# A change to a kernel

A Trainium2 kernel in raw Bass. Each change is traced through the code before it is run; then its result is given, and at the end why.

## The inputs

From the reference program:

~~~python
kernel_name = 'mk_perceiver_d1_seqx_r2_ac9f15'
~~~

The reference program's inputs, by name, type and shape:

~~~text
x: float32 [1, 256, 2048]
ctx_4096: float32 [1, 25088, 2048]
L0_attn_Wq: float32 [2048, 64, 32]
L0_attn_bq: float32 [64, 32]
L0_attn_Wk: float32 [2048, 64, 8]
L0_attn_bk: float32 [64, 8]
L0_attn_Wv: float32 [2048, 64, 8]
L0_attn_bv: float32 [64, 8]
L0_ffn_W_base: float32 [2048, 2048]
L0_ffn_b_base: float32 [2048]
L0_ffn_W_gate: float32 [8, 2048]
L0_ffn_A: float32 [8, 16, 2048]
L0_ffn_B: float32 [8, 2048, 16]
~~~

## The kernel

This version passes the check below. Parts that the changes do not touch are left out, as marked.

~~~python
from contextlib import ExitStack
import concourse.bass as bass
from concourse import mybir
F32 = mybir.dt.float32
U32 = mybir.dt.uint32
ALU = mybir.AluOpType
ACT = mybir.ActivationFunctionType
AX = mybir.AxisListType
F32R = mybir.dt.float32r
BF16 = mybir.dt.bfloat16
P = 128
BANK = 512
LN_EPS = 1e-5
LOWEST = -3.0e38
RING = 2
X_RING = 4
PLAIN_BANK = 2
SCORE_BANK = 2
MID_BANK = 4
OUT_BANK = 6
def perceiver_block(nc, x, ctx, wq, bq, wk, bk, wv, bv, w_base, b_base, w_gate, lora_a, lora_b, out):
    _, TOK, DIM = x.shape
    KEYS = ctx.shape[1]
    DH, HEADS = bq.shape
    KVH = bk.shape[1]
    REP = HEADS // KVH
    EXPERTS, RANK, _ = lora_a.shape
    OUTF = w_base.shape[0]
    TT = TOK // P
    DC = DIM // P
    KB = 512
    KT = KB // P
    NB = KEYS // KB
    PIECES = 4
    QKC = DH * KVH
    ER = EXPERTS * RANK
    AG = ER + EXPERTS
    SCALE = 1.0 / float(DH) ** 0.5
    FB = OUTF // KB
    OCT = P // 8
    SQ = 32
    QR = P // SQ
    QF = DIM // QR
    RG = KB // SQ
    HALF = QF // 2
    CH = DC // 2
    RING_CH = 4
    RING_TR = 4
    AHEAD = 3
    assert TT == 2 and QKC == BANK and ER == P and NB * KB == KEYS and NB % 2 == 1 and DIM == PIECES * BANK
    X_GROUPS = TT * DC // 4
    G_X0 = 0
    G_PT = G_X0 + X_GROUPS
    G_X1 = G_PT + TT * NB
    G_A = G_X1 + X_GROUPS
    G_GATE = G_A + DC // 4
    G_X2 = G_GATE + 1
    X_START = (G_X0, G_X1, G_X2)
    H_V = 0
    H_B = H_V + 2 * TT
    H_ATT = H_B + DC // 4
    with ExitStack() as stack:
        def sem(name):
            return stack.enter_context(nc.semaphore(name))
        cursor = [(nc.sbuf_base + 63) // 64 * 64]
        def room(size):
            at = cursor[0]
            cursor[0] += (size + 31) // 32 * 32
            assert cursor[0] <= nc.sbuf_usable_end
            return at
        def put(at, name, shape, dt=F32):
            return nc.alloc_sbuf_tensor_at(name, shape, dt, offset=at)
        def sb(name, shape, dt=F32):
            size = 4
            for n in shape[1:]:
                size *= n
            return put(room(size), name, shape, dt)
        KIB = 1024
        at_raw = room(16 * KIB)
        at_quart = room(32 * KIB)
        at_hi = room(32 * KIB)
        at_lo = room(32 * KIB)
        at_chunk = room(16 * KIB)
        at_probs = room(22 * KIB)
        raw = put(at_raw, "raw", [P, 2, KT, BANK])
        quart = put(at_quart, "quart", [P, 2, RG, HALF])
        nat_hi = put(at_hi, "nat_hi", [P, PIECES, KT, BANK], F32R)
        nat_lo = put(at_lo, "nat_lo", [P, PIECES, KT, BANK], F32R)
        tr = sb("tr", [P, RING_TR, KB])
        ch_hi = put(at_chunk, "ch_hi", [P, RING_CH, KB], F32R)
        ch_lo = put(at_chunk + 8 * KIB, "ch_lo", [P, RING_CH, KB], F32R)
        probs = put(at_probs, "probs", [P, TT, KB])
# ... lines 93 to 95 left out
        wq_out = put(at_probs + 20 * KIB, "wq_out", [P, QKC])
# ... lines 97 to 99 left out
        ident = sb("ident", [P, P])
# ... lines 101 to 104 left out
        x_nat = put(at_chunk, "x_nat", [P, TT, DIM])
        qk_nat = put(at_chunk, "qk_nat", [P, 2, TT, 3, QKC], BF16)
        qk_rest = put(at_chunk + 12 * KIB, "qk_rest", [P, 2, QKC])
        v_dup = put(at_lo + 12 * KIB, "v_dup", [P, TT, KVH, 2, DH])
        q_t = put(at_raw, "q_t", [P, P, DH], BF16)
        k_t = put(at_probs, "k_t", [P, P, DH], BF16)
        x_hat2 = put(at_probs, "x_hat2", [P, TT, DIM])
        bias_kv = put(at_quart + 16 * KIB, "bias_kv", [P, 2 * QKC])
        a_nat = put(at_lo, "a_nat", [P, DIM])
        b_nat = put(at_quart + 24 * KIB, "b_nat", [P, DC, ER])
        v_t = put(at_hi + 18 * KIB, "v_t", [P, TT, P // 2, 2 * (KVH + 1)])
        att_e = put(at_hi + 28 * KIB, "att_e", [P, 2, BANK])
        att_t = put(at_lo, "att_t", [P, 4, 4, P])
        o_norm = put(at_lo + 8 * KIB, "o_norm", [P, KVH, P])
        b_t = put(at_lo + 12 * KIB, "b_t", [P, OUTF])
        late_rows = put(at_lo + 20 * KIB, "late_rows", [P, DIM])
        ag_hi = put(at_hi, "ag_hi", [P, DC, AG], F32R)
# ... lines 122 to 135 left out
        def late(name, shape, dt=F32):
            size = 4
            for n in shape[1:]:
                size *= n
            at = late_at[0]
            late_at[0] += (size + 31) // 32 * 32
            assert late_at[0] <= at_lo + 32 * KIB
            return put(at, name, shape, dt)
# ... lines 144 to 159 left out
        ps = stack.enter_context(nc.psum_tensor("ps", [P, 8, BANK], F32))
        qk_dram = nc.dram_tensor("qk_dram", (2, 3, KVH, TOK, DH), BF16)
        wq_dram = nc.dram_tensor("wq_dram", (DIM, QKC), F32)
# ... lines 163 to 165 left out
        bias_loaded = sem("bias_loaded")
# ... lines 167 to 174 left out
        group_done = sem("group_done")
        hi_drained = sem("hi_drained")
        lo_drained = sem("lo_drained")
        plain_done = sem("plain_done")
        plain_drained = sem("plain_drained")
        nat_hi_ready = sem("nat_hi_ready")
        nat_ready = [sem(f"nat_ready{j}") for j in range(PIECES)]
        chunk_transposed = sem("chunk_transposed")
        chunk_hi = sem("chunk_hi")
        chunk_split = sem("chunk_split")
# ... lines 185 to 200 left out
        qkv_done = sem("qkv_done")
# ... lines 202 to 207 left out
        qk_stored = sem("qk_stored")
        qk_back = sem("qk_back")
        a_loaded = sem("a_loaded")
        b_loaded = sem("b_loaded")
        gate_loaded = sem("gate_loaded")
# ... lines 213 to 236 left out
            def __init__(self, i, step):
                self.i, self.step, self.parity = i, step, (1 + step) % 2
                self.first = isinstance(i, int) and i < 0
                self.last = isinstance(i, int) and 2 * i + 1 + step == NB - 1
                self.over = isinstance(i, int) and 2 * i + 1 + step == NB
            def times(self, n, plus=0):
                if isinstance(self.i, int):
                    return n * (2 * self.i + 1 + self.step) + plus
                return self.i * (2 * n) + n * (1 + self.step) + plus
        def piece_of(v, by_tiles):
            return (v % PIECES, v // PIECES) if by_tiles else (v // TT, v % TT)
        def out_bank(v, by_tiles):
            return SCORE_BANK + v - PIECES if by_tiles and v >= PIECES else OUT_BANK + v % 2
        FIRST = Turn(-1, 1)
        PAIRS = (NB - 3) // 2
        REST = (Turn(PAIRS, 0), Turn(PAIRS, 1))
        def in_pairs(eng, work, start=0, end=PAIRS):
            with eng.Fori(start, end) as i:
                for step in range(2):
                    work(Turn(i, step))
        block = stack.enter_context(nc.Block())
        @block.sync
        def _(sp):
            def load_rows(j, src):
                sp.dma_start(raw[:, j % 2], src).then_inc(raw_loaded[j], 16)
            def ctx_rows(row0, j):
                return ctx[0, bass.ds(row0, KB), j * BANK:(j + 1) * BANK].rearrange("(t p) d -> p t d", p=P)
            def load_quarters(h, src):
                for a in range(QR):
                    sp.dma_start(quart[a * SQ:(a + 1) * SQ, h], src(a)).then_inc(quart_loaded[h], 16)
            def ctx_quarter(row0, h):
                return lambda a: ctx[0, bass.ds(row0, KB), a * QF + h * HALF:a * QF + (h + 1) * HALF].rearrange(
                    "(r j) x -> j r x", j=SQ)
            def load_in_chunks(to, src, a, done):
                sp.dma_start(to.rearrange("p (c a i) -> p a c i", a=QR, i=SQ)[:, a],
                             src[:, a * QF:(a + 1) * QF].rearrange("p (c i) -> p c i", i=SQ)).then_inc(done, 16)
# ... lines 273 to 278 left out
            def stream(turn, rows_src, quarter_src):
# ... lines 280 to 284 left out
                def second_half():
                    sp.wait_ge(chunk_transposed, turn.times(DC, DC))
                    load_quarters(1, quarter_src(1))
                if turn.first:
                    second_half()
                for j in range(2):
                    sp.wait_ge(nat_ready[j + 2], turn.times(1, 1))
                    load_rows(j, rows_src(j))
                if not turn.first and not turn.last:
                    second_half()
            def next_block(turn):
                row0 = turn.times(KB, KB)
                stream(turn, lambda j: ctx_rows(row0, j), lambda h: ctx_quarter(row0, h))
# ... lines 298 to 302 left out
            stream(REST[1], lambda j: wk_rows[:, 4 * j:4 * j + 4, :],
                   lambda h: (lambda a: w_quart[0, h, a]))
            sp.wait_ge(chunk_used, DC * NB)
            sp.dma_start(x_nat[:], x_dram).then_inc(x_again, 16)
            sp.wait_ge(chunk_transposed, DC * NB)
            for col, b_ in enumerate((bk, bv)):
                sp.dma_start(bias_kv[0:1, col * QKC:(col + 1) * QKC],
                             b_.rearrange("(a d) h -> a (d h)", a=1)).then_inc(bias_loaded, 16)
            for e in range(EXPERTS):
                sp.dma_start(b_nat[:, :, e * RANK:(e + 1) * RANK],
                             lora_b[e].rearrange("(o p) r -> p o r", p=P)).then_inc(b_loaded, 16)
            sp.wait_ge(wq_stored, 16 * DC)
            def store_qk(n, w):
                for t in range(TT):
                    sp.wait_ge(qk_split, TT * n + t + 1)
                    sp.dma_start(qk_dram[w, :, :, t * P:(t + 1) * P].rearrange("s g m d -> m (s g) d"),
                                 qk_nat[:, w, t].rearrange("p s (g d) -> p (s g) d", d=DH)).then_inc(qk_stored, 16)
                sp.wait_ge(qk_stored, TT * (n + 1) * 16)
            def heads_back(w, to, parts):
                for k, part in enumerate(parts):
                    for t in range(TT):
                        at = P // TT * t + KVH * k
                        sp.dma_start(to[at:at + KVH], qk_dram[w, part, :, t * P:(t + 1) * P]).then_inc(qk_back, 16)
            order = [(n, src, j) for n, src in enumerate((wk_rows, wq_rows, wv_rows)) for j in range(PIECES)]
            for n, src, j in order[2:]:
                if (n, j) == (2, 1):
                    store_qk(0, 1)
                    heads_back(1, k_t, K_PARTS)
                sp.wait_ge(nat_ready[(j + 2) % 4], NB + n + (j >= 2))
                load_rows(j, src[:, 4 * j:4 * j + 4, :])
            store_qk(1, 0)
            for j in range(PIECES):
                sp.wait_ge(nat_ready[j], NB + 3)
            heads_back(0, q_t, Q_PARTS)
            sp.wait_ge(qkv_done, 3 * TT)
            for a in range(QR):
                load_in_chunks(a_nat[:], lora_a.rearrange("e r d -> (e r) d"), a, a_loaded)
            for a in range(QR):
                load_in_chunks(late_rows[64:64 + EXPERTS, :], w_gate, a, gate_loaded)
            sp.dma_start(late_rows[32:33, :], b_base.rearrange("(a d) -> a d", a=1)).then_inc(gate_loaded, 16)
            sp.wait_ge(plain_done, H_ATT)
            for ob in range(FB):
                for h in range(2):
                    if ob:
                        sp.wait_ge(chunk_transposed, DC * (NB + ob - 1) + CH * (h + 1))
                    if ob or h:
                        load_quarters(h, lambda a: w_quart[ob, h, a])
            for i in range(FB * TT):
                ob, t = i // TT, i % TT
                sp.wait_ge(y_ready, i + 1)
                sp.dma_start(out_dram[:, t, ob * KB:(ob + 1) * KB], acc[:, t, ob * KB:(ob + 1) * KB]).then_inc(stored, 16)
            sp.wait_ge(stored, 16 * FB * TT)
        @block.gpsimd
        def _(pool):
            pool.memset(ident[:, :], 0.0).then_inc(consts_set, 1)
            pool.memset(ones[:, :], 1.0).then_inc(consts_set, 1)
            pool.iota(iota8[:, :], [[1, EXPERTS]], base=0, channel_multiplier=0,
# ... lines 360 to 367 left out
            def lo_piece(j, ready):
                pool.wait_ge(nat_hi_ready, ready)
                pool.tensor_tensor(nat_lo[:, j], raw[:, j % 2], nat_hi[:, j].bitcast(F32), ALU.subtract).then_inc(nat_ready[j], 1)
            def split_block(turn):
                for j in range(PIECES):
                    lo_piece(j, turn.times(PIECES, j + 1))
            split_block(FIRST)
            with pool.Fori(0, DC) as i:
# ... lines 376 to 385 left out
                pool.wait_ge(wq_half, i * 2 + 2)
                pool.tensor_tensor(wq_out[:], w4[:, :, 0], w4[:, :, 2], ALU.add).then_inc(wq_summed, 1)
                pool.wait_ge(wq_summed, i + 1)
                pool.dma_start(wq_dram[bass.ds(i * P, P)], wq_out[:]).then_inc(wq_stored, 16)
            in_pairs(pool, split_block, DC, PAIRS)
            for turn in REST:
                split_block(turn)
            for n in range(3):
                for j in range(PIECES):
                    lo_piece(j, (NB + n) * PIECES + j + 1)
            pool.wait_ge(wq_stored, 16 * DC)
            pool.wait_ge(qkv_done, 3 * TT)
            pool.memset(v_t[:, :, :, :], 0.0).then_inc(v_zeroed, 1)
            pool.wait_ge(v_zeroed, 1)
            for j in range(2):
                pool.memset(v_t[DH * j:DH * (j + 1), :, :, (KVH + 1) * j + KVH], 1.0).then_inc(v_zeroed, 1)
        @block.scalar
        def _(act):
            def bank4(bank):
                return ps[:, bank, :].rearrange("p (a m) -> p a m", a=4)
            def hi_group(g, bank, dst, src):
                act.wait_ge(group_done, g + 1)
                act.copy(dst, src).then_inc(hi_drained, 1)
            def plain_group(h, dst):
                act.wait_ge(plain_done, h + 1)
                act.copy(dst, bank4(PLAIN_BANK + h % 2)).then_inc(plain_drained, 1)
            def hi_x_tile(g0, tile):
                for k in range(tile * X_GROUPS // TT, (tile + 1) * X_GROUPS // TT):
                    hi_group(g0 + k, k % X_RING, xt_hi[:, (k % 4) * 4:(k % 4) * 4 + 4, (k // 4) * P:(k // 4 + 1) * P],
                             bank4(k % X_RING))
            def hi_chunk(number, c):
                act.wait_ge(chunk_transposed, number + 1)
                if not isinstance(number, int) or number >= RING_CH:
                    act.wait_ge(chunk_used, number + 1 - RING_CH)
                act.copy(ch_hi[:, c % RING_CH, :], tr[:, c % RING_TR, :]).then_inc(chunk_hi, 1)
            def hi_layer_norm(n, *between):
                for t in range(TT):
                    act.wait_ge(var_ready, TT * n + t + 1)
                    act.activation(std[:, t:t + 1], var_eps[:, t:t + 1], ACT.Sqrt).then_inc(std_ready, 1)
                    if between and t == 0:
                        between[0]()
                    hi_x_tile(X_START[n], t)
                    if between and t == 0:
                        between[1]()
            def hi_piece(j, loads, free, users):
                act.wait_ge(raw_loaded[j], loads)
                if users is not None:
                    act.wait_ge(users, free)
                act.copy(nat_hi[:, j], raw[:, j % 2]).then_inc(nat_hi_ready, 1)
            def softmax(turn):
                new, old = 1 - turn.parity, turn.parity
                for q in range(TT):
                    act.wait_ge(max_ready, turn.times(TT, q + 1 - TT))
                    act.activation(probs[:, q, :], ps[:, SCORE_BANK + TT * new + q, :], ACT.Exp,
                                   bias=neg_max[:, new, q:q + 1],
                                   accum_out=row_sum[:, q:q + 1]).then_inc(probs_ready, 1)
                    act.activation(alpha[:, q:q + 1], neg_max[:, old, q:q + 1], ACT.Exp,
                                   bias=neg_max[:, new, q:q + 1], scale=-1.0).then_inc(alpha_ready, 1)
            def probs_group(turn, q):
                hi_group(turn.times(TT, G_PT + q - TT), q, pt_hi[:, q], bank4(q))
            def row_piece(turn, j):
                hi_piece(j, turn.times(16, 16), turn.times(8, 2 * j + 2 - 8), None if turn.first else out_ready)
            ROWS = {10: (0, 1, 2), 11: (3,)}
            FIRST_ROWS = {4: (0,), 6: (1,), 11: (2,), 15: (3,)}
            def iteration(turn):
                if not turn.first:
                    softmax(turn)
                for c in range(RING_CH, DC if turn.last else DC + RING_CH):
                    hi_chunk(turn.times(DC, c), c)
                    if c in (5, 6) and not turn.first:
                        probs_group(turn, c - 5)
                    for j in (FIRST_ROWS if turn.first else ROWS).get(c, ()):
                        row_piece(turn, j)
# ... lines 459 to 469 left out
            def wk_pieces(*pieces):
                for j in pieces:
                    hi_piece(j, (NB + 1) * 16, 8 * (NB - 1) + PIECES + j + 1, out_ready)
# ... lines 473 to 476 left out
            def split_qk(n, w):
                for t in range(TT):
                    act.wait_ge(qkv_done, n * TT + t + 1)
                    act.copy(qk_nat[:, w, t, 0].rearrange("p (g d) -> p g d", g=KVH),
                             ps[:, QKV_BANKS[n] + t, :].rearrange("p (d g) -> p g d", g=KVH)).then_inc(qk_part1, 1)
                for t in range(TT):
                    act.wait_ge(qk_rested, n * TT + t + 1)
                    act.copy(qk_nat[:, w, t, 1], qk_rest[:, t]).then_inc(qk_part2, 1)
# ... lines 485 to 489 left out
            src = ps[:, QKV_BANKS[2], :].rearrange("p (d g) -> p g d", g=KVH)
            act.copy(v_dup[:, 0, :, 0, :], src).then_inc(v_copied[0], 1)
            act.copy(v_dup[:, 0, :, 1, :], src).then_inc(v_copied[0], 1)
            act.wait_ge(v_zeroed, 3)
            for k in range(2 * TT):
                t, half = k // 2, k % 2
                act.wait_ge(plain_done, H_V + k + 1)
                for j in range(2):
                    rows, col = slice(DH * j, DH * (j + 1)), (KVH + 1) * j + 4 * half
                    tokens = bank4(PLAIN_BANK + k % 2)[rows].rearrange("p g (m j) -> p g m j", j=2)[:, :, :, j]
                    last = act.copy(v_t[rows, t, :, col:col + 4].rearrange("p m g -> p g m"), tokens)
                    if j == 1:
                        last.then_inc(plain_drained, 1)
            for k in range(DC // 4):
                plain_group(H_B + k, b_t[:, 4 * k * P:(4 * k + 4) * P].rearrange("p (a m) -> p a m", a=4))
            for k in range(DC // 4):
                hi_group(G_A + k, 0, ag_hi[:, 4 * k:4 * k + 4, 0:ER], bank4((G_A + k) % RING))
            hi_group(G_GATE, 0, ag_hi[:, :, ER:AG], ps[:, G_GATE % RING, 0:DC * EXPERTS].rearrange("p (c n) -> p c n", c=DC))
            act.wait_ge(qk_stored, 4 * 16)
            for c in range(RING_CH):
                hi_chunk(DC * NB + c, c)
            for o in range(OCT + 1):
                if o < OCT:
                    act.wait_ge(att_shifted, o + 1)
                    act.activation(att_e[:, o % 2, :], att_e[:, o % 2, :], ACT.Exp, scale=SCALE).then_inc(att_exped, 1)
                if o >= 1:
                    if o - 1 >= 4:
                        act.wait_ge(att_out, o - 4)
                    plain_group(H_ATT + o - 1, att_t[:, (o - 1) % 4])
# ... lines 519 to 526 left out
        def _(dve):
            chain = [0]
            end = Turn(NB // 2, 0)
            def link(ins):
                chain[0] += 1
                ins.then_inc(dve_step, 1)
                dve.wait_ge(dve_step, chain[0])
            def bank4(bank):
                return ps[:, bank, :].rearrange("p (a m) -> p a m", a=4)
            def lo_group(g, dst, src, hi):
                dve.wait_ge(hi_drained, g + 1)
                dve.tensor_tensor(dst, src, hi.bitcast(F32), ALU.subtract).then_inc(lo_drained, 1)
            def lo_x_tile(g0, tile):
                for k in range(tile * X_GROUPS // TT, (tile + 1) * X_GROUPS // TT):
                    c, t = slice((k % 4) * 4, (k % 4) * 4 + 4), slice((k // 4) * P, (k // 4 + 1) * P)
                    lo_group(g0 + k, xt_lo[:, c, t], bank4(k % X_RING), xt_hi[:, c, t])
            def layer_norm(n, src, dst, before=None):
                def statistics(t):
                    if before is not None:
                        before(t)
                    for i in range(4):
                        last = dve.bn_stats(stats[:, t, i, :], src[:, t, i * 512:(i + 1) * 512])
                    link(last)
                    link(dve.bn_aggr(mean_var[:, t, :], stats[:, t].rearrange("p a b -> p (a b)")))
                    dve.tensor_scalar(var_eps[:, t:t + 1], mean_var[:, t, 1:2], LN_EPS, None, ALU.add).then_inc(var_ready, 1)
                def normalise(t):
                    inverse, other = ln_a[:, t:t + 1], ln_b[:, t:t + 1]
                    dve.wait_ge(std_ready, TT * n + t + 1)
                    link(dve.reciprocal(inverse, std[:, t:t + 1]))
                    link(dve.tensor_tensor(other, var_eps[:, t:t + 1], inverse, ALU.mult))
                    link(dve.tensor_tensor(inverse, other, std[:, t:t + 1], ALU.add))
                    link(dve.tensor_scalar(other, inverse, 0.5, None, ALU.mult))
                    link(dve.reciprocal(inverse, other))
                    to, from_ = dst[:, t, :], src[:, t, :]
                    if n != 1:
                        to = to.rearrange("p (c a i) -> p a c i", a=QR, i=SQ)
                        from_ = from_.rearrange("p (a c i) -> p a c i", a=QR, i=SQ)
                    dve.tensor_scalar(to, from_, mean_var[:, t, 0:1], inverse,
                                      ALU.subtract, ALU.mult).then_inc(xhat_ready, 1)
                statistics(0)
                normalise(0)
                if n == 1:
                    add_pieces(end, range(PIECES, 2 * PIECES))
                    lo_x_tile(X_START[n], 0)
                statistics(1)
                if n != 1:
                    lo_x_tile(X_START[n], 0)
                normalise(1)
                lo_x_tile(X_START[n], 1)
            layer_norm(0, x_in, x_hat0, lambda t: dve.wait_ge(x_loaded[t], 16))
            def transpose_chunk(number, c, blocks):
                if not isinstance(number, int) or number >= RING_TR:
                    dve.wait_ge(chunk_split, number + 1 - RING_TR)
                if c % CH == 0:
                    dve.wait_ge(quart_loaded[c // CH % 2], blocks)
                src = quart[:, c // CH % 2].rearrange("p r (c i) -> p c r i", i=SQ)[:, c % CH]
                dve.transpose(tr[:, c % RING_TR, :].rearrange("p (r i) -> p r i", i=SQ), src).then_inc(chunk_transposed, 1)
            def lo_chunk(number, c):
                dve.wait_ge(chunk_hi, number + 1)
                dve.tensor_tensor(ch_lo[:, c % RING_CH, :], tr[:, c % RING_TR, :], ch_hi[:, c % RING_CH, :].bitcast(F32),
                                  ALU.subtract).then_inc(chunk_split, 1)
            def first_chunks(number, blocks):
                for c in range(AHEAD):
                    transpose_chunk(number + c, c, blocks)
                for c in range(RING_CH):
                    lo_chunk(number + c, c)
                    transpose_chunk(number + c + AHEAD, c + AHEAD, blocks)
            first_chunks(0, 16 * QR)
            def maxima(turn):
                new, old = 1 - turn.parity, turn.parity
                dve.wait_ge(max_ready, turn.times(TT, -TT))
                for q in range(TT):
                    if q == 0:
                        dve.wait_ge(scores_ready, turn.times(1))
                    else:
                        dve.wait_ge(chunk_used, turn.times(DC))
                    dve.tensor_reduce(blk_max[:, q:q + 1], ps[:, SCORE_BANK + TT * new + q, :], AX.X, ALU.max,
                                      negate=True).then_inc(blkmax_ready, 1)
                    dve.wait_ge(blkmax_ready, turn.times(TT, q + 1 - TT))
                    dve.tensor_tensor(neg_max[:, new, q:q + 1], neg_max[:, old, q:q + 1],
                                      blk_max[:, q:q + 1], ALU.min).then_inc(max_ready, 1)
            def rescale(turn):
                dve.wait_ge(acc_updated, turn.times(8, 2 - 8))
                dve.wait_ge(denom_ready, turn.times(1, -1))
                dve.wait_ge(alpha_ready, turn.times(TT))
                dve.tensor_tensor(denom_s[:, :], denom[:, :], alpha[:, :], ALU.mult).then_inc(denom_scaled, 1)
                dve.wait_ge(denom_scaled, turn.times(1))
                dve.tensor_tensor(denom[:, :], denom_s[:, :], row_sum[:, :], ALU.add).then_inc(denom_ready, 1)
            def add_pieces(turn, vs):
                for v in vs:
                    dc, q = piece_of(v, turn.over)
                    piece = acc[:, q, dc * BANK:(dc + 1) * BANK]
                    dve.wait_ge(out_ready, turn.times(8, v + 1 - 8))
                    dve.scalar_tensor_tensor(piece, piece, alpha[:, q:q + 1], ps[:, out_bank(v, turn.over), :],
                                             ALU.mult, ALU.add).then_inc(acc_updated, 1)
            def probs_group(turn, q):
                lo_group(turn.times(TT, G_PT + q - TT), pt_lo[:, q], bank4(q), pt_hi[:, q])
# ... lines 624 to 626 left out
                def transposes(c):
                    for n in following[c]:
                        if n < DC or not turn.last:
                            transpose_chunk(turn.times(DC, n), n, turn.times(16 * QR, 16 * QR * (2 if n >= DC else 1)))
# ... lines 631 to 655 left out
            def x1_tile(t):
                if t == 0:
                    add_pieces(end, range(PIECES))
                dve.wait_ge(acc_updated, 8 * (NB - 1) + 2 + PIECES * (t + 1))
                if t == 0:
                    dve.wait_ge(denom_ready, NB)
                    link(dve.reciprocal(denom_s[:, :], denom[:, :]))
                    dve.wait_ge(x_again, 16)
                link(dve.scalar_tensor_tensor(acc[:, t, :], acc[:, t, :], denom_s[:, t:t + 1], x_nat[:, t, :],
                                              ALU.mult, ALU.add))
            layer_norm(1, acc, x_nat, x1_tile)
            for n, w in enumerate((1, 0)):
                for t in range(TT):
                    dve.wait_ge(qk_part1, TT * n + t + 1)
                    if n > 0:
                        dve.wait_ge(qk_split, TT * (n - 1) + t + 1)
                    dve.tensor_tensor(qk_rest[:, t].rearrange("p (g d) -> p g d", g=KVH),
                                      ps[:, QKV_BANKS[n] + t, :].rearrange("p (d g) -> p g d", g=KVH),
                                      qk_nat[:, w, t, 0].rearrange("p (g d) -> p g d", g=KVH),
                                      ALU.subtract).then_inc(qk_rested, 1)
                for t in range(TT):
                    dve.wait_ge(qk_part2, TT * n + t + 1)
                    dve.tensor_tensor(qk_nat[:, w, t, 2], qk_rest[:, t], qk_nat[:, w, t, 1],
                                      ALU.subtract).then_inc(qk_split, 1)
            dve.wait_ge(qkv_done, 3 * TT)
            src = ps[:, QKV_BANKS[2] + 1, :].rearrange("p (d g) -> p g d", g=KVH)
            dve.tensor_copy(v_dup[:, 1, :, 0, :], src).then_inc(v_copied[1], 1)
            dve.tensor_copy(v_dup[:, 1, :, 1, :], src).then_inc(v_copied[1], 1)
            for k in range(DC // 4):
                lo_group(G_A + k, ag_lo[:, 4 * k:4 * k + 4, 0:ER], bank4((G_A + k) % RING), ag_hi[:, 4 * k:4 * k + 4, 0:ER])
            lo_group(G_GATE, ag_lo[:, :, ER:AG], ps[:, G_GATE % RING, 0:DC * EXPERTS].rearrange("p (c n) -> p c n", c=DC),
                     ag_hi[:, :, ER:AG])
            dve.wait_ge(plain_done, H_V + 2 * TT)
            dve.wait_ge(qk_stored, 4 * 16)
            first_chunks(DC * NB, 16 * QR * (NB + 1))
            def att_norm(h):
                dve.wait_ge(att_out, 8 * (h + 1))
                for b in range(2):
                    o_ps = ps[:, OUT_BANK + b, 0:32 * (KVH + 1)].rearrange("p (m n) -> p m n", n=KVH + 1)
                    dve.reciprocal(att_rs[:, b, :], o_ps[:, :, KVH]).then_inc(att_recip, 1)
                for b in range(2):
                    o_ps = ps[:, OUT_BANK + b, 0:32 * (KVH + 1)].rearrange("p (o m n) -> p n o m", o=4, n=KVH + 1)
                    dve.wait_ge(att_recip, 2 * h + b + 1)
                    dst = o_norm[:, :, h * 64:(h + 1) * 64].rearrange("p g (o b m) -> p g o b m", o=4, b=2)[:, :, :, b]
                    factors = att_rs[:, b, :].rearrange("p (o m) -> p o m", o=4).unsqueeze(1).broadcast_to([P, KVH, 4, 8])
                    dve.tensor_tensor(dst, o_ps[:, 0:KVH], factors, ALU.mult).then_inc(att_normed, 1)
                dve.wait_ge(att_normed, 2 * h + 2)
            for o in range(OCT):
                dve.wait_ge(att_scores, o + 1)
                sc = ps[:, MID_BANK + o % 2, :].rearrange("p (m e) -> p m e", e=DH)
                dve.tensor_reduce(att_max[:, o % 2, :], sc, AX.X, ALU.max).then_inc(att_maxed, 1)
                dve.wait_ge(att_maxed, o + 1)
                if o >= 2:
                    dve.wait_ge(plain_done, H_ATT + o - 1)
                dve.tensor_tensor(att_e[:, o % 2, :].rearrange("p (m e) -> p m e", e=DH), sc,
                                  att_max[:, o % 2, :].unsqueeze(2).broadcast_to([P, 8, DH]),
                                  ALU.subtract).then_inc(att_shifted, 1)
                dve.wait_ge(att_shifted, o + 1)
                if o == 9:
                    att_norm(0)
            att_norm(1)
            def x2_tile(t):
                for half in range(2):
                    dve.wait_ge(att_back, half + 1)
                    dst = acc[:, t, :].rearrange("p (d g j) -> p d g j", g=KVH, j=REP)[:, :, 4 * half:4 * half + 4, :]
                    src = ps[:, MID_BANK + half, :].rearrange("p (g t d) -> p t d g", g=4, t=TT)[:, t]
                    last = dve.tensor_tensor(dst, dst, src.unsqueeze(3).broadcast_to([P, DH, 4, REP]), ALU.add)
                link(last)
# ... lines 724 to 766 left out
        def _(pe):
            def product(bank, a_hi, a_lo, b_hi, b_lo, start, stop=False):
                out_ = ps[:, bank, 0:b_hi.shape[-1]]
                pe.matmul(out_, a_hi, b_hi, start=start, stop=False)
                pe.matmul(out_, a_hi, b_lo, start=False, stop=False)
                return pe.matmul(out_, a_lo, b_hi, start=False, stop=stop)
            def group(g, bank, ins, back=RING):
                if not isinstance(g, int) or g >= back:
                    pe.wait_ge(lo_drained, g + 1 - back)
                for a, src in enumerate(ins):
                    last = pe.transpose(ps[:, bank, a * P:(a + 1) * P], src, ident[:, :])
                last.then_inc(group_done, 1)
            def x_groups(n, g0, src, tiles=range(TT)):
                for k in [k for k in range(X_GROUPS) if k // 4 in tiles]:
                    if k % 4 == 0:
                        pe.wait_ge(xhat_ready, TT * n + k // 4 + 1)
                    if k == 2 and n == 1:
                        pe.wait_ge(acc_updated, 8 * (NB - 1) + 2 + PIECES + 2)
                    if k == 2 and n == 2:
                        pe.wait_ge(plain_drained, H_ATT + OCT)
                    group(g0 + k, k % X_RING, back=k + 1 if k < X_RING else X_RING, ins=
                          [src[:, k // 4, ((k % 4) * 4 + a) * P:((k % 4) * 4 + a + 1) * P] for a in range(4)])
            def x_part(part, c, t):
                return part[:, c, t * P:(t + 1) * P]
            def plain_group(h, ins):
                if h >= 2:
                    pe.wait_ge(plain_drained, h - 1)
                for a, src in enumerate(ins):
                    last = pe.transpose(ps[:, PLAIN_BANK + h % 2, a * P:(a + 1) * P], src, ident[:, :])
                last.then_inc(plain_done, 1)
# ... lines 797 to 799 left out
            def chunk_scores(turn, c):
                pe.wait_ge(chunk_split, turn.times(DC, c + 1))
                for q in range(TT):
                    last = product(SCORE_BANK + TT * turn.parity + q, x_part(xt_hi, c, q), x_part(xt_lo, c, q),
                                   ch_hi[:, c % RING_CH, :], ch_lo[:, c % RING_CH, :], start=(c == 0), stop=(c == DC - 1))
                    if q == 0 and c == DC - 1:
                        last.then_inc(scores_ready, 1)
                last.then_inc(chunk_used, 1)
            def probs_group(turn, q):
                pe.wait_ge(probs_ready, turn.times(TT, q + 1 - TT))
                group(turn.times(TT, G_PT + q - TT), q, [probs[:, q, a * P:(a + 1) * P] for a in range(4)])
            def weighted_rows(turn):
                pe.wait_ge(lo_drained, turn.times(TT, G_PT))
                for v in range(TT * PIECES):
                    dc, q = piece_of(v, turn.over)
                    pe.wait_ge(nat_ready[dc], turn.times(1))
                    if not (turn.over and v >= PIECES):
                        pe.wait_ge(acc_updated, turn.times(8, v + 1 - 8))
                    for t in range(KT):
                        last = product(out_bank(v, turn.over), pt_hi[:, q, t, :], pt_lo[:, q, t, :],
                                       nat_hi[:, dc, t, :], nat_lo[:, dc, t, :], start=(t == 0), stop=(t == KT - 1))
                    last.then_inc(out_ready, 1)
            def iteration(turn):
                for c in range(DC):
                    chunk_scores(turn, c)
                    if c in (2, 3) and not turn.first:
                        probs_group(turn, c - 2)
                    if c == 6 and not turn.first:
                        weighted_rows(turn)
# ... lines 829 to 833 left out
            for q in range(TT):
                probs_group(end, q)
            weighted_rows(end)
            bias = (bias_kv[0:1, 0:QKC], wq_out[0:1, :], bias_kv[0:1, QKC:2 * QKC])
            def projection(n, c, t):
                last = product(QKV_BANKS[n] + t, x_part(xt_hi, c, t), x_part(xt_lo, c, t),
                               nat_hi[:, c // 4, c % 4, :], nat_lo[:, c // 4, c % 4, :],
                               start=False, stop=(c == DC - 1))
                if c == DC - 1:
                    last.then_inc(qkv_done, 1)
                elif c % 4 == 3 and t == TT - 1:
                    last.then_inc(w_used, 1)
            def projection_bias(n, t):
                pe.matmul(ps[:, QKV_BANKS[n] + t, :], ones[0:1, :], bias[n], start=True, stop=False)
            for t in range(TT):
                x_groups(1, G_X1, x_nat, tiles=(t,))
                if t == 0:
                    pe.wait_ge(dve_step, DVE_BIAS_STEP)
                    pe.wait_ge(bias_loaded, 2 * 16)
                    pe.wait_ge(acc_updated, 8 * NB + 2)
                projection_bias(0, t)
                pe.wait_ge(lo_drained, G_X1 + X_GROUPS // TT * (t + 1))
                for c in range(DC):
                    if c % 4 == 0:
                        pe.wait_ge(nat_ready[c // 4], NB + 1)
                    projection(0, c, t)
            for n in (1, 2):
# ... lines 861 to 866 left out
                for c in range(DC):
                    if c % 4 == 0:
                        pe.wait_ge(nat_ready[c // 4], NB + n + 1)
                    for t in range(TT):
                        projection(n, c, t)
            for k in range(2 * TT):
                t, half = k // 2, k % 2
                if half == 0:
                    pe.wait_ge(v_copied[t], 2)
                plain_group(H_V + k, [v_dup[:, t, 4 * half + a].rearrange("p r e -> p (r e)") for a in range(4)])
            pe.wait_ge(b_loaded, 16 * EXPERTS)
            for k in range(DC // 4):
                plain_group(H_B + k, [b_nat[:, 4 * k + a, :] for a in range(4)])
            pe.wait_ge(a_loaded, 16 * QR)
            for k in range(DC // 4):
                group(G_A + k, (G_A + k) % RING, [a_nat[:, (4 * k + a) * P:(4 * k + a + 1) * P] for a in range(4)])
            pe.wait_ge(gate_loaded, 16 * (QR + 1))
            pe.wait_ge(lo_drained, G_GATE - 1)
            for c in range(DC):
                last = pe.transpose(ps[:, G_GATE % RING, c * EXPERTS:(c + 1) * EXPERTS],
                                    late_rows[64:64 + EXPERTS, c * P:(c + 1) * P],
                                    ident[64:64 + EXPERTS, 64:64 + EXPERTS])
            last.then_inc(group_done, 1)
            pe.wait_ge(qk_back, 16 * TT * (len(Q_PARTS) + len(K_PARTS)))
            pe.wait_ge(plain_drained, H_V + 2 * TT)
            for o in range(OCT + 2):
                if o < OCT:
# ... lines 894 to 905 left out
                if o >= 2:
                    oo = o - 2
                    pe.wait_ge(plain_drained, H_ATT + oo + 1)
                    if oo == 8:
                        pe.wait_ge(att_normed, 2)
# ... lines 911 to 922 left out
            x_groups(2, G_X2, x_hat2)
            pe.wait_ge(lo_drained, G_X2 + X_GROUPS)
            for t in range(TT):
                for c in range(DC):
                    last = product(MID_BANK + t, x_part(xt_hi, c, t), x_part(xt_lo, c, t), ag_hi[:, c, :], ag_lo[:, c, :],
                                   start=(c == 0), stop=(c == DC - 1))
                last.then_inc(router_done, 1)
            for ob in range(FB):
                bank = BASE_BANKS[ob % 2]
                if ob >= 2:
                    pe.wait_ge(y_ready, TT * (ob - 1))
                for t in range(TT):
                    pe.matmul(ps[:, bank + t, :], ones[32:33, :], late_rows[32:33, ob * KB:(ob + 1) * KB], start=True, stop=False)
                for c in range(DC):
                    w = DC * ob + c
                    pe.wait_ge(chunk_split, DC * NB + w + 1)
                    for t in range(TT):
                        last = product(bank + t, x_part(xt_hi, c, t), x_part(xt_lo, c, t),
# ... lines 941 to 951 left out
Q_PARTS = (0, 0, 1, 1, 0, 2)
K_PARTS = (0, 1, 0, 1, 2, 0)
QKV_BANKS = (4, 6, 4)
BASE_BANKS = (6, 4)
DVE_BIAS_STEP = 15
_INS = ["x", "ctx_4096", "L0_attn_Wq", "L0_attn_bq", "L0_attn_Wk", "L0_attn_bk", "L0_attn_Wv", "L0_attn_bv",
        "L0_ffn_W_base", "L0_ffn_b_base", "L0_ffn_W_gate", "L0_ffn_A", "L0_ffn_B"]
def kernel(**inputs):
# ... lines 960 to 964 left out
    for name in _INS:
        a = np.ascontiguousarray(inputs[name])
        arrays[f"in_{name}_dram"] = a
        args.append(nc.dram_tensor(f"in_{name}_dram", a.shape, mybir.dt.from_np(a.dtype), kind="ExternalInput").ap())
    out = nc.dram_tensor("out_dram", inputs["x"].shape, F32, kind="ExternalOutput").ap()
# ... lines 970 to 973 left out
~~~

## The check

Each version is built for the chip and then run in the instruction-level simulator with its race detector on. The run must end, and the outputs must be finite and agree with the reference within bounds. A version can fail by a data race, a semaphore race, a deadlock, NaN or inf, wrong values, a read of memory that it has not written, or a refusal by the build. The simulator fills memory that was never written with NaN and refuses most reads of bytes that still belong to an earlier tile.

## Change 1, to the kernel above

~~~diff
--- before.py
+++ after.py
@@ -56,9 +56,9 @@
     G_GATE = G_A + DC // 4
     G_X2 = G_GATE + 1
     X_START = (G_X0, G_X1, G_X2)
-    H_V = 0
-    H_B = H_V + 2 * TT
-    H_ATT = H_B + DC // 4
+    H_B = 0
+    H_V = H_B + DC // 4
+    H_ATT = H_V + 2 * TT
     with ExitStack() as stack:
         def sem(name):
             return stack.enter_context(nc.semaphore(name))
@@ -86,7 +86,9 @@
         quart = put(at_quart, "quart", [P, 2, RG, HALF])
         nat_hi = put(at_hi, "nat_hi", [P, PIECES, KT, BANK], F32R)
         nat_lo = put(at_lo, "nat_lo", [P, PIECES, KT, BANK], F32R)
-        tr = sb("tr", [P, RING_TR, KB])
+        at_tr = room(8 * KIB)
+        tr = put(at_tr, "tr", [P, RING_TR, KB])
+        a_nat = put(at_tr, "a_nat", [P, DIM])
         ch_hi = put(at_chunk, "ch_hi", [P, RING_CH, KB], F32R)
         ch_lo = put(at_chunk + 8 * KIB, "ch_lo", [P, RING_CH, KB], F32R)
         probs = put(at_probs, "probs", [P, TT, KB])
@@ -105,12 +107,11 @@
         x_nat = put(at_chunk, "x_nat", [P, TT, DIM])
         qk_nat = put(at_chunk, "qk_nat", [P, 2, TT, 3, QKC], BF16)
         qk_rest = put(at_chunk + 12 * KIB, "qk_rest", [P, 2, QKC])
-        v_dup = put(at_lo + 12 * KIB, "v_dup", [P, TT, KVH, 2, DH])
+        v_dup = put(at_lo, "v_dup", [P, TT, KVH, 2, DH])
         q_t = put(at_raw, "q_t", [P, P, DH], BF16)
         k_t = put(at_probs, "k_t", [P, P, DH], BF16)
         x_hat2 = put(at_probs, "x_hat2", [P, TT, DIM])
-        bias_kv = put(at_quart + 16 * KIB, "bias_kv", [P, 2 * QKC])
-        a_nat = put(at_lo, "a_nat", [P, DIM])
+        side_rows = put(at_quart + 16 * KIB, "side_rows", [P, DIM])
         b_nat = put(at_quart + 24 * KIB, "b_nat", [P, DC, ER])
         v_t = put(at_hi + 18 * KIB, "v_t", [P, TT, P // 2, 2 * (KVH + 1)])
         att_e = put(at_hi + 28 * KIB, "att_e", [P, 2, BANK])
@@ -306,19 +307,24 @@
             sp.dma_start(x_nat[:], x_dram).then_inc(x_again, 16)
             sp.wait_ge(chunk_transposed, DC * NB)
             for col, b_ in enumerate((bk, bv)):
-                sp.dma_start(bias_kv[0:1, col * QKC:(col + 1) * QKC],
+                sp.dma_start(side_rows[0:1, col * QKC:(col + 1) * QKC],
                              b_.rearrange("(a d) h -> a (d h)", a=1)).then_inc(bias_loaded, 16)
             for e in range(EXPERTS):
                 sp.dma_start(b_nat[:, :, e * RANK:(e + 1) * RANK],
                              lora_b[e].rearrange("(o p) r -> p o r", p=P)).then_inc(b_loaded, 16)
+            for a in range(QR):
+                load_in_chunks(side_rows[64:64 + EXPERTS, :], w_gate, a, gate_loaded)
+            sp.wait_ge(chunk_split, DC * NB)
+            for a in range(QR):
+                load_in_chunks(a_nat[:], lora_a.rearrange("e r d -> (e r) d"), a, a_loaded)
             sp.wait_ge(wq_stored, 16 * DC)
             def store_qk(n, w):
                 for t in range(TT):
                     sp.wait_ge(qk_split, TT * n + t + 1)
                     sp.dma_start(qk_dram[w, :, :, t * P:(t + 1) * P].rearrange("s g m d -> m (s g) d"),
                                  qk_nat[:, w, t].rearrange("p s (g d) -> p (s g) d", d=DH)).then_inc(qk_stored, 16)
-                sp.wait_ge(qk_stored, TT * (n + 1) * 16)
             def heads_back(w, to, parts):
+                sp.wait_ge(qk_stored, TT * (2 - w) * 16)
                 for k, part in enumerate(parts):
                     for t in range(TT):
                         at = P // TT * t + KVH * k
@@ -327,6 +333,7 @@
             for n, src, j in order[2:]:
                 if (n, j) == (2, 1):
                     store_qk(0, 1)
+                if (n, j) == (2, 2):
                     heads_back(1, k_t, K_PARTS)
                 sp.wait_ge(nat_ready[(j + 2) % 4], NB + n + (j >= 2))
                 load_rows(j, src[:, 4 * j:4 * j + 4, :])
@@ -335,12 +342,9 @@
                 sp.wait_ge(nat_ready[j], NB + 3)
             heads_back(0, q_t, Q_PARTS)
             sp.wait_ge(qkv_done, 3 * TT)
-            for a in range(QR):
-                load_in_chunks(a_nat[:], lora_a.rearrange("e r d -> (e r) d"), a, a_loaded)
-            for a in range(QR):
-                load_in_chunks(late_rows[64:64 + EXPERTS, :], w_gate, a, gate_loaded)
-            sp.dma_start(late_rows[32:33, :], b_base.rearrange("(a d) -> a d", a=1)).then_inc(gate_loaded, 16)
-            sp.wait_ge(plain_done, H_ATT)
+            sp.dma_start(late_rows[32:33, :], b_base.rearrange("(a d) -> a d", a=1)).then_inc(bias_loaded, 16)
+            sp.wait_ge(plain_done, H_V)
+            sp.wait_ge(group_done, G_GATE + 1)
             for ob in range(FB):
                 for h in range(2):
                     if ob:
@@ -390,9 +394,8 @@
             in_pairs(pool, split_block, DC, PAIRS)
             for turn in REST:
                 split_block(turn)
-            for n in range(3):
-                for j in range(PIECES):
-                    lo_piece(j, (NB + n) * PIECES + j + 1)
+            for j in range(PIECES):
+                lo_piece(j, NB * PIECES + j + 1)
             pool.wait_ge(wq_stored, 16 * DC)
             pool.wait_ge(qkv_done, 3 * TT)
             pool.memset(v_t[:, :, :, :], 0.0).then_inc(v_zeroed, 1)
@@ -490,6 +493,10 @@
             src = ps[:, QKV_BANKS[2], :].rearrange("p (d g) -> p g d", g=KVH)
             act.copy(v_dup[:, 0, :, 0, :], src).then_inc(v_copied[0], 1)
             act.copy(v_dup[:, 0, :, 1, :], src).then_inc(v_copied[0], 1)
+            for k in range(DC // 4):
+                plain_group(H_B + k, b_t[:, 4 * k * P:(4 * k + 4) * P].rearrange("p (a m) -> p a m", a=4))
+                hi_group(G_A + k, 0, ag_hi[:, 4 * k:4 * k + 4, 0:ER], bank4((G_A + k) % RING))
+            hi_group(G_GATE, 0, ag_hi[:, :, ER:AG], ps[:, G_GATE % RING, 0:DC * EXPERTS].rearrange("p (c n) -> p c n", c=DC))
             act.wait_ge(v_zeroed, 3)
             for k in range(2 * TT):
                 t, half = k // 2, k % 2
@@ -500,18 +507,13 @@
                     last = act.copy(v_t[rows, t, :, col:col + 4].rearrange("p m g -> p g m"), tokens)
                     if j == 1:
                         last.then_inc(plain_drained, 1)
-            for k in range(DC // 4):
-                plain_group(H_B + k, b_t[:, 4 * k * P:(4 * k + 4) * P].rearrange("p (a m) -> p a m", a=4))
-            for k in range(DC // 4):
-                hi_group(G_A + k, 0, ag_hi[:, 4 * k:4 * k + 4, 0:ER], bank4((G_A + k) % RING))
-            hi_group(G_GATE, 0, ag_hi[:, :, ER:AG], ps[:, G_GATE % RING, 0:DC * EXPERTS].rearrange("p (c n) -> p c n", c=DC))
             act.wait_ge(qk_stored, 4 * 16)
-            for c in range(RING_CH):
-                hi_chunk(DC * NB + c, c)
             for o in range(OCT + 1):
                 if o < OCT:
                     act.wait_ge(att_shifted, o + 1)
                     act.activation(att_e[:, o % 2, :], att_e[:, o % 2, :], ACT.Exp, scale=SCALE).then_inc(att_exped, 1)
+                if AHEAD <= o < AHEAD + RING_CH:
+                    hi_chunk(DC * NB + o - AHEAD, o - AHEAD)
                 if o >= 1:
                     if o - 1 >= 4:
                         act.wait_ge(att_out, o - 4)
@@ -585,13 +587,11 @@
                 dve.wait_ge(chunk_hi, number + 1)
                 dve.tensor_tensor(ch_lo[:, c % RING_CH, :], tr[:, c % RING_TR, :], ch_hi[:, c % RING_CH, :].bitcast(F32),
                                   ALU.subtract).then_inc(chunk_split, 1)
-            def first_chunks(number, blocks):
-                for c in range(AHEAD):
-                    transpose_chunk(number + c, c, blocks)
-                for c in range(RING_CH):
-                    lo_chunk(number + c, c)
-                    transpose_chunk(number + c + AHEAD, c + AHEAD, blocks)
-            first_chunks(0, 16 * QR)
+            for c in range(AHEAD):
+                transpose_chunk(c, c, 16 * QR)
+            for c in range(RING_CH):
+                lo_chunk(c, c)
+                transpose_chunk(c + AHEAD, c + AHEAD, 16 * QR)
             def maxima(turn):
                 new, old = 1 - turn.parity, turn.parity
                 dve.wait_ge(max_ready, turn.times(TT, -TT))
@@ -665,6 +665,10 @@
                                               ALU.mult, ALU.add))
             layer_norm(1, acc, x_nat, x1_tile)
             for n, w in enumerate((1, 0)):
+                for j in range(PIECES):
+                    dve.wait_ge(nat_hi_ready, (NB + 1 + n) * PIECES + j + 1)
+                    dve.tensor_tensor(nat_lo[:, j], raw[:, j % 2], nat_hi[:, j].bitcast(F32),
+                                      ALU.subtract).then_inc(nat_ready[j], 1)
                 for t in range(TT):
                     dve.wait_ge(qk_part1, TT * n + t + 1)
                     if n > 0:
@@ -685,9 +689,6 @@
                 lo_group(G_A + k, ag_lo[:, 4 * k:4 * k + 4, 0:ER], bank4((G_A + k) % RING), ag_hi[:, 4 * k:4 * k + 4, 0:ER])
             lo_group(G_GATE, ag_lo[:, :, ER:AG], ps[:, G_GATE % RING, 0:DC * EXPERTS].rearrange("p (c n) -> p c n", c=DC),
                      ag_hi[:, :, ER:AG])
-            dve.wait_ge(plain_done, H_V + 2 * TT)
-            dve.wait_ge(qk_stored, 4 * 16)
-            first_chunks(DC * NB, 16 * QR * (NB + 1))
             def att_norm(h):
                 dve.wait_ge(att_out, 8 * (h + 1))
                 for b in range(2):
@@ -700,6 +701,8 @@
                     factors = att_rs[:, b, :].rearrange("p (o m) -> p o m", o=4).unsqueeze(1).broadcast_to([P, KVH, 4, 8])
                     dve.tensor_tensor(dst, o_ps[:, 0:KVH], factors, ALU.mult).then_inc(att_normed, 1)
                 dve.wait_ge(att_normed, 2 * h + 2)
+            dve.wait_ge(group_done, G_A + DC // 4)
+            dve.wait_ge(qk_stored, 4 * 16)
             for o in range(OCT):
                 dve.wait_ge(att_scores, o + 1)
                 sc = ps[:, MID_BANK + o % 2, :].rearrange("p (m e) -> p m e", e=DH)
@@ -711,6 +714,10 @@
                                   att_max[:, o % 2, :].unsqueeze(2).broadcast_to([P, 8, DH]),
                                   ALU.subtract).then_inc(att_shifted, 1)
                 dve.wait_ge(att_shifted, o + 1)
+                if 1 <= o <= AHEAD + RING_CH:
+                    if o > AHEAD:
+                        lo_chunk(DC * NB + o - 1 - AHEAD, o - 1 - AHEAD)
+                    transpose_chunk(DC * NB + o - 1, o - 1, 16 * QR * (NB + 1))
                 if o == 9:
                     att_norm(0)
             att_norm(1)
@@ -834,7 +841,7 @@
             for q in range(TT):
                 probs_group(end, q)
             weighted_rows(end)
-            bias = (bias_kv[0:1, 0:QKC], wq_out[0:1, :], bias_kv[0:1, QKC:2 * QKC])
+            bias = (side_rows[0:1, 0:QKC], wq_out[0:1, :], side_rows[0:1, QKC:2 * QKC])
             def projection(n, c, t):
                 last = product(QKV_BANKS[n] + t, x_part(xt_hi, c, t), x_part(xt_lo, c, t),
                                nat_hi[:, c // 4, c % 4, :], nat_lo[:, c // 4, c % 4, :],
@@ -869,24 +876,23 @@
                         pe.wait_ge(nat_ready[c // 4], NB + n + 1)
                     for t in range(TT):
                         projection(n, c, t)
+            pe.wait_ge(b_loaded, 16 * EXPERTS)
+            pe.wait_ge(a_loaded, 16 * QR)
+            for k in range(DC // 4):
+                plain_group(H_B + k, [b_nat[:, 4 * k + a, :] for a in range(4)])
+                group(G_A + k, (G_A + k) % RING, [a_nat[:, (4 * k + a) * P:(4 * k + a + 1) * P] for a in range(4)])
+            pe.wait_ge(gate_loaded, 16 * QR)
+            pe.wait_ge(lo_drained, G_GATE - 1)
+            for c in range(DC):
+                last = pe.transpose(ps[:, G_GATE % RING, c * EXPERTS:(c + 1) * EXPERTS],
+                                    side_rows[64:64 + EXPERTS, c * P:(c + 1) * P],
+                                    ident[64:64 + EXPERTS, 64:64 + EXPERTS])
+            last.then_inc(group_done, 1)
             for k in range(2 * TT):
                 t, half = k // 2, k % 2
                 if half == 0:
                     pe.wait_ge(v_copied[t], 2)
                 plain_group(H_V + k, [v_dup[:, t, 4 * half + a].rearrange("p r e -> p (r e)") for a in range(4)])
-            pe.wait_ge(b_loaded, 16 * EXPERTS)
-            for k in range(DC // 4):
-                plain_group(H_B + k, [b_nat[:, 4 * k + a, :] for a in range(4)])
-            pe.wait_ge(a_loaded, 16 * QR)
-            for k in range(DC // 4):
-                group(G_A + k, (G_A + k) % RING, [a_nat[:, (4 * k + a) * P:(4 * k + a + 1) * P] for a in range(4)])
-            pe.wait_ge(gate_loaded, 16 * (QR + 1))
-            pe.wait_ge(lo_drained, G_GATE - 1)
-            for c in range(DC):
-                last = pe.transpose(ps[:, G_GATE % RING, c * EXPERTS:(c + 1) * EXPERTS],
-                                    late_rows[64:64 + EXPERTS, c * P:(c + 1) * P],
-                                    ident[64:64 + EXPERTS, 64:64 + EXPERTS])
-            last.then_inc(group_done, 1)
             pe.wait_ge(qk_back, 16 * TT * (len(Q_PARTS) + len(K_PARTS)))
             pe.wait_ge(plain_drained, H_V + 2 * TT)
             for o in range(OCT + 2):
@@ -927,6 +933,7 @@
                     last = product(MID_BANK + t, x_part(xt_hi, c, t), x_part(xt_lo, c, t), ag_hi[:, c, :], ag_lo[:, c, :],
                                    start=(c == 0), stop=(c == DC - 1))
                 last.then_inc(router_done, 1)
+            pe.wait_ge(bias_loaded, 3 * 16)
             for ob in range(FB):
                 bank = BASE_BANKS[ob % 2]
                 if ob >= 2:
~~~

### Trace

1. Hunks in order.
- Plain numbering becomes H_B=0..3, H_V=4..7, H_ATT=8 (unchanged; DC=16, TT=2).
- `tr` gets a named offset and `a_nat` moves onto it (8 KiB).
- `v_dup` moves to at_lo+0. `bias_kv` becomes `side_rows`, 8 KiB at quart+16 KiB.
- Sync: the gate and A loads come early; `store_qk` loses its wait and `heads_back` gains one; k_t goes back at (2,2); `late_rows[32]` increments `bias_loaded`; the quarter gate becomes `plain_done` H_V plus `group_done` G_GATE+1.
- Pool makes lo pieces for wk only; DVE makes those of wq and wv.
- ACT: the b, A and gate drains precede the v drains; `hi_chunk` moves into the attention loop.
- DVE: `first_chunks` is removed, and its later use is spread over o=1..7; two waits change.
- PE: b and A interleaved, then gate, then v; a wait on `bias_loaded` 48 is added.

2. Plain banks. Bank is 2+h%2; H_B=0 and H_V=4 are both even, so ACT's `PLAIN_BANK + k % 2` still matches. PE for h waits `plain_drained` h-1: h=2 waits 1, h=4 waits 3, h=7 waits 6. ACT drains b0, A0, b1, A1, ..., gate, then v, which is PE's order. First use of banks 2 and 3: earlier tenants are x1 groups, and PE waited `lo_drained` G_X1+8 before the t=1 projection, so they are empty. Attention waits `plain_drained` H_V+4=8, which covers all v_t writes.

3. Group banks. G_A=16+2NB and G_GATE=20+2NB are even. G_A+2 waits `lo_drained` G_A+1, and DVE supplies it from lo_group after its v_dup copies. Does DVE need anything PE issues later? Its v copies need `qkv_done` 6, already past on PE. The gate goes to bank 0 and waits `lo_drained` G_GATE-1, so group G_A+2 is gone. No cycle.

4. `a_nat` over `tr`. Load follows `sp.wait_ge(chunk_split, DC * NB)`. Could a transpose still write tr? In the last turn `if n < DC or not turn.last` stops at chunk DC·NB-1, and lo_chunk follows `chunk_hi`, so ACT's reads of tr are over too. Can that wait hang sync? It sits after `chunk_used` DC·NB, which already implies it. The next tr writer is the o=1 transpose, after `dve.wait_ge(group_done, G_A + DC // 4)`; PE signals completion on its last transpose of each group. Closed on both ends.

5. `side_rows`, bytes 16 to 24 KiB of quart, beside `b_nat` at 24 to 32. Half 1 is 16 to 32 KiB; sync waits `chunk_transposed` DC·NB before writing, and the last turn skips second_half. Overwrite comes with `load_quarters(1, ...)` at ob=0, now behind `plain_done` 4 (b_nat read) and `group_done` G_GATE+1 (gate rows read). Bias row 0 was read by earlier matmuls, and the Trainium skill's TensorE page says matmuls finish in program order. Gate transposes use partitions 64..71 on both operands. Whether an unseen buffer sits at quart+20 KiB is not printed.

6. `v_dup` at at_lo 0..8 KiB, that is nat_lo piece 0. Writers follow `qkv_done`: DVE's wait for 6 is printed, ACT's is not. Even at 5, PE is left only with c=15, piece 3. Next tenant of 0..8 KiB is `att_t`, written by plain_group(8+), which waits `plain_done` 9, after all v transposes. `b_t` at 12..20 KiB is now written before those transposes; the old v_dup lay there, the new one does not. `o_norm` at 8..12 KiB is disjoint too. So the removed DVE wait on `plain_done` loses nothing in v_dup. Banks 4 and 5: PE waits `v_copied` before scores.

7. `late_rows` row 32 follows `qkv_done` 6 and increments `bias_loaded` to 48. PE's earlier wait for 32 was passed before `qkv_done` could reach 6, so the third increment cannot satisfy it. PE reads the row after waiting 48.

8. qk traffic. heads_back(1) waits 2·1·16=32, both k stores; store_qk(1,0) is issued only later, so no other increment meets 32. heads_back(0) waits 64. ACT and DVE wait 64 before touching ch_hi/ch_lo, which overlay qk_nat and qk_rest. ACT's wait precedes its attention loop, and DVE's precedes o=0.

9. nat_lo by DVE. n=0: waits `nat_hi_ready` (NB+1)·4+j+1, i.e. wq; n=1: (NB+2)·4+j+1, wv. nat_ready[j] is raised by Pool to NB+1, by DVE to NB+2 and NB+3. Can DVE's increment overtake Pool's? For wq piece j ACT must overwrite nat_hi[j] only after PE used wk piece j, and PE waits nat_ready[j] at NB+1 first. The ACT guard for wq is not printed, but PE's reads of nat_hi need it regardless. Sync reuses raw only after these increments: (1,2) waits nat_ready[0] ≥ NB+2.

10. Deadlock there? DVE does lo wq 0..3 before the k split. ACT must therefore make hi wq before `split_qk(0, 1)`, whose second half waits `qk_rested` from DVE; likewise hi wv before split_qk(1, 0). Those calls are in left-out lines. Sync loads wv 1 only after store_qk(0,1), so ACT's k split precedes wv's later pieces; the order pieces(wq), split k, pieces(wv), split q is the natural one and fits. With it: DVE lo wq, PE wq product, DVE k split, store at (2,1), wv 1 loads, DVE lo wv. It runs through. `DVE_BIAS_STEP` counts only link() calls, and none were added.

11. Attention chunks. DVE o=1..3 transposes c=0..2; o=4 lo 0 then transpose 3; o=7 lo 3 then transpose 6: seven transposes and four lo chunks, as first_chunks gave. ACT at o=3..6 makes hi 0..3. DVE o=4 lo 0 waits ACT o=3, which needs `att_shifted` 4 (DVE o=3) and plain group H_ATT+1, fed by exp 1. DVE o=7 waits ACT o=6, which needs `att_shifted` 7 (DVE o=6). ACT's `att_out` wait at o=5 is for 1; PE's attention is partly left out, but the printed part adds no chunk wait. Transpose c=4 into tr slot 0 waits `chunk_split` DC·NB+1, given at o=4. All seven read quart half 0, already loaded by the last stream.

12. Operands: the new DVE subtraction is SBUF to SBUF from partition 0, F32R output like lo_chunk; legal. Forecast: no fault in the printed lines. The riskiest new access is the A load over `tr`, closed by `sp.wait_ge(chunk_split, DC * NB)` before it and DVE's `group_done` wait after it. What remains is ACT's unseen piece order and unseen buffers in quart; a pass is expected.

Verdict before the run: it passes the check (chance of passing: 83 in 100).

### Result

The version passed the check.

## Why change 1 passed

A near version failed with a data race:

~~~text
RaceCondition: Single-core race (core 0)
READ(late_rows_84) without proper synchronization with prior op WRITE(late_rows_84) that updates bias_loaded to 48, but this READ only waited on bias_loaded >= 32. The prior op is SDMA packets on HWDGE queue of SP (qSPDynamicHW) engines 0 (#654 on engine 0).
Prior Instruction I-404 :  SP DMACopy wait:S[qkv_done]>=6 out=[dt.float32@late_rows_84_set+65536:[[2048, 1], [1, 2048]]] in=[dt.float32@in_L0_ffn_b_base_dram_set:[[2048, 1], [1, 2048]]] queue=qSPDynamicHW mode=Copy oob_is_err=True cce_op=AluOpType.bypass single_packet=False ant_dge_precooked=True  update:S[bias_loaded]+=16
[cut]
~~~

From that version to this one:

~~~diff
--- before.py
+++ after.py
@@ -934,4 +934,5 @@
                                    start=(c == 0), stop=(c == DC - 1))
                 last.then_inc(router_done, 1)
+            pe.wait_ge(bias_loaded, 3 * 16)
             for ob in range(FB):
                 bank = BASE_BANKS[ob % 2]
~~~

The easiest place to break is the bias row of the base projection. The change moves its load off `gate_loaded`: `sp.dma_start(late_rows[32:33, :], ...)` now does `.then_inc(bias_loaded, 16)`, the third increment of that semaphore, while PE's early wait is still `pe.wait_ge(bias_loaded, 2 * 16)`, which covers only the two `side_rows` loads. The old wait that covered this row, `pe.wait_ge(gate_loaded, 16 * (QR + 1))`, became `16 * QR`, so the gate wait no longer reaches it.

The line that keeps it right is `pe.wait_ge(bias_loaded, 3 * 16)`, before the `ob` loop whose matmuls read `late_rows[32:33, ...]`. The near version differs by that line alone. Its message names the write of `late_rows` that "updates bias_loaded to 48" and a read that "only waited on bias_loaded >= 32"; the prior instruction is I-404, waiting on `qkv_done` 6. The reader is cut off, but is likely the PE bias matmul.

The rule comes from the message, and the DMA page agrees: a DMA's data has landed only when its full increment of 16 has arrived, so a wait on its semaphore that is to cover it must be for the total that includes it. Being issued long before gives no order.

The move of `a_nat` onto `tr` holds by printed waits: `chunk_split` before the load of `a_nat`, and `group_done` before its bytes become `tr` again.

On a chip. No chip run of this version is shown, and a pass in the simulator leaves that open.

The trace in hindsight. The forecast was right. Step 7 decided the case: it took the third increment to 48 and the PE wait that meets it, and also showed that the early wait for 32 cannot be met by the third load, which is issued after `qkv_done` 6. The closing step ranked the A load over `tr` as riskiest instead; that reuse is closed by the lines it quoted. Step 10 guessed the order of ACT's wq and wv pieces from left-out lines, step 9 an unprinted ACT guard, and step 5 left open an unseen buffer beside `side_rows`; the pass settles these for the simulator only.

To carry over. When a change moves a DMA's increment to another semaphore, check that the reader waits for the new total on that semaphore, since the old wait's lowered count no longer covers the load.
